# A change to a kernel

A Trainium2 kernel in raw Bass. Each change is traced through the code before it is run; then its result is given, and at the end why.

## The inputs

The reference program's inputs, by name, type and shape:

~~~text
x: float32 [64, 32, 512]
itok_B_3_7: int32 [64]
itok_B_2_6: int32 [64]
L0_cond_weight: float32 [8, 512, 512]
L0_ffn_gate: float32 [8, 16]
L0_ffn_kernel: float32 [512, 512]
L0_ffn_bias: float32 [512]
L0_ffn_lora_A: float32 [16, 32, 512]
L0_ffn_lora_B: float32 [16, 512, 32]
L0_ffn_lora_A_shared: float32 [32, 512]
L0_ffn_lora_B_shared: float32 [512, 32]
L1_cond_W_gate: float32 [1376, 512]
L1_cond_W_up: float32 [1376, 512]
L1_cond_W_down: float32 [512, 1376]
L1_cond_A_gate: float32 [1, 16, 16, 512]
L1_cond_B_gate: float32 [1, 16, 1376, 16]
L1_cond_A_up: float32 [1, 16, 16, 512]
L1_cond_B_up: float32 [1, 16, 1376, 16]
L1_cond_A_down: float32 [1, 16, 16, 1376]
L1_cond_B_down: float32 [1, 16, 512, 16]
L1_ffn_W: float32 [512, 512]
L1_ffn_b: float32 [512]
L1_ffn_A: float32 [64, 512]
L1_ffn_B: float32 [512, 64]
L1_ffn_gate_w: float32 [4, 512]
L1_ffn_gate_b: float32 [4]
~~~

## The kernel

This version passes the check below. Parts that the changes do not touch are left out, as marked.

~~~python
from contextlib import ExitStack
import numpy as np
import concourse.bass as bass
from concourse import mybir
F32 = mybir.dt.float32
F32R = mybir.dt.float32r
I32 = mybir.dt.int32
U32 = mybir.dt.uint32
ACT = mybir.ActivationFunctionType
ALU = mybir.AluOpType
AX = mybir.AxisListType
P = 128
ITEMS, ITEM_T, D = 64, 32, 512
TOKENS = ITEMS * ITEM_T
C = D // P
N_COND = 8
GROUPS, N_LORA, RANK0 = 8, 16, 32
BI = 4
BT = BI * ITEM_T
NBLK = (ITEMS + N_COND * (BI - 1)) // BI
SLOTS = NBLK * BI
F = 1376
NF = -(-F // P)
N_ADP, RANK1 = 16, 16
GI = P // RANK1
GT = GI * ITEM_T
RANKS = (8, 16, 32, 64)
RMAX = RANKS[-1]
NR = len(RANKS)
RS = RMAX + NR
LINKS = 9 + NR
TB = 512
NTB = TOKENS // TB
# ... lines 34 to 36 left out
RING = 4
AHEAD = 3
W_EVERY = TOKENS // BT // N_COND
GPB = TB * GROUPS // TOKENS
R2 = GPB * RANK0
STAB = 3 * P
FIX = 3 * D
NBIN = N_ADP
# ... lines 45 to 53 stand in the diff
CONST_AT = {}
_at = 0
for _k, _w in CONST_W.items():
# ... lines 57 to 62 stand in the diff
    def put(name, a):
        a = np.asarray(a, np.float32)
        a = a.reshape(a.shape[0], -1)
        c[:a.shape[0], CONST_AT[name]:CONST_AT[name] + a.shape[1]] = a
    p = np.arange(P)[:, None]
    put("ident", np.eye(P))
    put("group_mask", p % R2 // RANK0 == np.arange(TB)[None] // (TOKENS // GROUPS))
    put("delta", p % RANK0 == np.arange(RANK0)[None])
    put("ones", np.ones((P, P)))
    put("before", np.arange(ITEMS)[:, None] < np.arange(ITEMS)[None])
    put("item_no", np.broadcast_to(np.arange(ITEMS)[:, None], (ITEMS, P)))
    put("adapter_no", np.broadcast_to(np.arange(N_ADP), (P, N_ADP)))
    put("adapter_eighth", np.broadcast_to(np.arange(N_COND) / N_COND, (P, N_COND)))
    put("fours", np.broadcast_to(BI * np.arange(ITEMS // BI), (P, ITEMS // BI)))
    put("slot_no", np.broadcast_to(np.arange(SLOTS), (P, SLOTS)))
    put("dummy", np.broadcast_to(ITEMS + np.arange(SLOTS), (P, SLOTS)))
    put("quadrant", p // ITEM_T == np.arange(BI)[None])
    put("row_in_item", p % ITEM_T)
    put("own_group", np.arange(ITEMS)[:, None] // GI == np.arange(GROUPS)[None])
# ... lines 82 to 93 left out
def two_layers(nc, a, out):
    with ExitStack() as ctx:
        base = -(-nc.sbuf_base // 64) * 64
        top = {"at": base}
        def sb(name, shape, dt, at=None):
            size = 4 * int(np.prod(shape[1:]))
            if at is None:
                at = top["at"]
                top["at"] = at + -(-size // 32) * 32
            return nc.alloc_sbuf_tensor_at(name, list(shape), dt, offset=at)
        def pair(name, shape, at=None):
# ... lines 105 to 111 left out
        const = sb("const", [P, CONST_N], F32)
# ... lines 113 to 125 left out
        xs_hi = sb("xs_t_hi", [P, AHEAD, C, BI, ITEM_T], F32R, at=xt_at)
        xs_lo = sb("xs_t_lo", [P, AHEAD, C, BI, ITEM_T], F32R, at=xt_at + AHEAD * 4 * D)
# ... lines 128 to 134 left out
        h0 = sb("h0", [P, RING, D], F32)
# ... lines 136 to 179 left out
        w_hi = sb("cond_w_hi", [P, N_COND, C * D], F32R)
        w_at = top["at"]
        w_raw = sb("cond_w_raw", [P, N_COND, C * D], F32)
# ... lines 183 to 188 left out
        ids1 = sb("ids1", [P, GROUPS], I32)
        ids1f = sb("ids1f", [P, GROUPS], F32)
        item_at = sb("item_at", [1, SLOTS], I32)
        idx_s = sb("idx_s", [P, NBLK], U32)
        blk_w = sb("blk_w", [1, SLOTS], I32)
# ... lines 194 to 198 left out
        onehot1 = sb("onehot1", [ITEMS, N_ADP], F32)
        rank1 = sb("rank1", [ITEMS, N_ADP], F32)
        count1 = sb("count1", [P, N_ADP], F32)
        miss = sb("miss", [P, 2, N_ADP], F32)
        upto = sb("upto", [P, 2, N_ADP], F32)
        below = sb("below", [P, 2, N_ADP], F32)
# ... lines 205 to 210 left out
        step_z = sb("step_z", [P, NBIN], F32)
        step_h = sb("step_h", [P, NBIN], F32)
        from_z = sb("from_z", [P, NBIN], F32)
        filler = sb("filler", [P, NBIN], F32)
        passed = sb("passed", [P, NBIN], F32)
        first4 = sb("first4", [P, NBIN], F32, at=step_at)
# ... lines 217 to 225 stand in the diff
        nblk = sb("nblk", [ITEMS, N_COND], F32)
        earlier = sb("earlier_n", [ITEMS, N_COND, N_COND], F32)
# ... lines 228 to 233 stand in the diff
        empty = sb("empty", [P, SLOTS], F32)
        dummy = sb("dummy_s", [P, SLOTS], F32)
        item_s = sb("item_s", [P, SLOTS], F32)
        sel_s = sb("sel_s", [P, NBLK, BI], F32)
        row_s = sb("row_s", [P, NBLK], F32)
        key = sb("key", [ITEMS, N_COND], F32)
# ... lines 240 to 249 left out
        gsel = sb("gsel", [P, 4, GROUPS * RANK0], F32, at=gsel_at)
        g_lo = sb("gsel_lo", [P, 4, GROUPS * RANK0], F32R, at=gsel_at)
        g_hi = sb("gsel_hi", [P, 4, GROUPS * RANK0], F32R, at=gsel_at + 4 * 4 * GROUPS * RANK0)
# ... lines 253 to 293 left out
        soft = sb("soft", [P, 12, SUB, NR], F32)
        assert top["at"] <= w_end
        psD = psum("psD", [P, 4, TB])
        psT = psum("psT", [P, TB])
        psG = psum("psG", [P, TB])
        psU = psum("psU", [P, TB])
# ... lines 300 to 305 stand in the diff
        def cst(name, rows=P):
            return const[0:rows, CONST_AT[name]:CONST_AT[name] + CONST_W[name]]
        def sixteen(rows=P):
# ... lines 309 to 315 stand in the diff
            gsel_f sh_hi_s g_hi_s la_hi_s la_lo_s lb_hi_s lb_lo_s sh_lo_s g_lo_s
            kern_ps kfold_s kern_f kern_hi kern_lo aeff_ps beff_ps aeff_done beff_even beff_odd
            w_hi_s w_lo_s xs_hi xs_lo c_ps c_out0 c_out1 c_st0 c_st1 c_st2 c_st3
            wf_hi_s wf_lo_s
            h0_in0 h0_in1 h0t_ps h0t_hi h0t_lo ae_s be_s ae_l be_l t0_ps t0_m t0_hi t0_lo x1_ps x1_f x1_hi_s x1_lo_s
            fix_in at_ps at_hi_s at_lo_s tg_ps tg_m tg_hi_s tg_lo_s bd_hi_s bd_lo_s
# ... lines 322 to 325 left out
        S = {n: sem(n) for n in names}
# ... lines 327 to 329 left out
        def alone(eng):
            eng.wait_ge(S["const_in"], 16)
        def last(fc, before=0):
            return isinstance(fc, int) and fc == NF - 1 - before
# ... lines 334 to 342 left out
        def item_cols(eng, b):
            _, at = nc.values_load_multi_w_load_instructions(item_at[0:1, b * BI:b * BI + BI], engines=[eng.engine],
                                                             min_val=0, max_val=TOKENS - ITEM_T)
            return at
        def block_cols(eng, t):
            cols = []
            for b in range(TB // BT * t, TB // BT * (t + 1)):
                _, at = nc.values_load_multi_w_load_instructions(item1_at[0:1, b * BI:b * BI + BI], engines=[eng.engine],
                                                                 min_val=0, max_val=TOKENS - ITEM_T)
                cols += at
            return cols
# ... lines 354 to 357 left out
        def multiplied(eng, blocks=NBLK):
            eng.wait_ge(S["c_ps"], blocks)
# ... lines 360 to 362 left out
        def ae_of(t):
            return a_eff[:, :, t * R2:t * R2 + R2].unsqueeze(2).broadcast_to([P, C, 2, R2])
        def doubled(ae):
            return ae[:].rearrange("p c (k n) -> p c k n", k=2)
        def tokens_of(t):
            return slice(t * TB, t * TB + TB)
# ... lines 369 to 396 stand in the diff
            sp.dma_start(lora_b[:], a["lora_b"]).then_inc(S["lora_b_in"], 16)
            multiplied(sp)
            scattered(sp)
            h0_rows = h0_dram[0:TOKENS, :].rearrange("(t s p) d -> t p s d", s=SUB, p=P)
            def load_h0(t):
# ... lines 402 to 404 left out
            def load_gu(fc, n):
                sp.wait_ge(S["gu_hi_s"], n)
                sp.wait_ge(S["gu_lo_s"], n)
                sp.dma_start(gu_raw[:], a["gu"][bass.ds(fc, 1), :, :].rearrange("f p n -> (f p) n")
# ... lines 409 to 414 left out
            def load_second():
# ... lines 416 to 418 left out
                sp.dma_start(wf_raw[:], a["wf"]).then_inc(S["late_in"], 16)
                sp.dma_start(ra_raw[:], a["ra"]).then_inc(S["late_in"], 16)
                sp.dma_start(rb_raw[0:RMAX], a["rb"]).then_inc(S["late_in"], 16)
                sp.dma_start(rb_raw[RMAX:2 * RMAX], a["rb"]).then_inc(S["late_in"], 16)
            def body(t):
                def load(fc, j, par):
# ... lines 425 to 429 left out
                    sp.dma_start(dn_raw[:], a["dn"][bass.ds(fc, 1), :, :].rearrange("f p n -> (f p) n")
# ... lines 431 to 443 left out
        @block.gpsimd
        def _(pool):
            def low(dst, x, hi, s):
                pool.tensor_tensor(dst, x, hi, ALU.subtract).then_inc(s, 1)
            def scatter(b):
# ... lines 449 to 454 stand in the diff
                scatter(b)
            multiplied(pool)
            pool.wait_ge(S["idx_tab_ready"], 2)
            def fixed(t):
                pool.wait_ge(S["at_ps"], NGT * t)
                pool.wait_ge(S["bd_hi_s"], t)
                pool.wait_ge(S["bd_lo_s"], t)
                for k, dst in enumerate((fix_a, fix_b)):
                    for g in range(NGT):
                        pool.indirect_dma_start(dst[:, g, :], None, fix_rows,
                                                bass.IndirectOffsetOnAxis(idx_fix[:, NGT * t + g, k:k + 1], 0)
                                                ).then_inc(S["fix_in"], 16)
            def rows(t, fc, par, n):
                pool.tensor_copy(idx_row[:, par, :].unsqueeze(2), idx_tab[:, NGT * t:NGT * t + NGT, bass.ds(fc, 1)]
# ... lines 469 to 488 left out
            def body(t):
                def step(fc, j, par):
# ... lines 491 to 494 left out
                    low(dn_lo[:, par, :], dn_raw[:], dn_hi[:, par, :], S["dn_lo_s"])
# ... lines 496 to 500 left out
                    if isinstance(fc, int) and fc == 0:
                        pool.wait_ge(S["bd_hi_s"], t + 1)
                        low(bd_lo[:], fix_b[:], bd_hi[:], S["bd_lo_s"])
                    if last(fc, 1) and t < NTB - 1:
                        fixed(t + 1)
                chunks(pool, step, 1, 2)
            fixed(0)
            for t in range(NTB):
                open_block(t)
# ... lines 510 to 532 stand in the diff
                act.wait_ge(S["c_ps"], b + 1)
# ... lines 534 to 551 stand in the diff
                if b + AHEAD < NBLK:
                    high_xs(b + AHEAD)
                if b % W_EVERY == 0 and b // W_EVERY + 2 < N_COND:
                    high_w(b // W_EVERY + 2)
                if b == NBLK - AHEAD:
                    act.wait_ge(S["lora_a_in"], 16)
                    multiplied(act, 16)
                    high(la_hi[:], lora_a[:], S["la_hi_s"])
            act.wait_ge(S["gsel_f"], 1)
            high(g_hi[:], gsel[:], S["g_hi_s"])
            multiplied(act)
            act.wait_ge(S["lora_b_in"], 16)
            high(lb_hi[:], lora_b[:], S["lb_hi_s"])
            for j in range(2):
                act.wait_ge(S["aeff_ps"], j + 1)
                act.activation(a_eff[:, 2 * j:2 * j + 2, :],
                               (psG if j == 0 else psU)[:].rearrange("p (c n) -> p c n", c=2), ACT.Copy
# ... lines 569 to 572 left out
            for j in range(NTB // 2):
                act.wait_ge(S["beff_ps"], j + 1)
                act.activation(b_eff[:, 2 * j, :], psD[0:R2, j, :], ACT.Copy).then_inc(S["beff_even"], 1)
# ... lines 576 to 629 left out
            def body(t):
                taken, placed = [], []
                def step(fc, j, par):
# ... lines 633 to 648 left out
                    act.activation(silu[:], psG[:], ACT.Silu).then_inc(S["silu_s"], 1)
# ... lines 650 to 655 left out
                    if first and t == 2:
                        act.wait_ge(S["late_in"], 64)
# ... lines 658 to 684 left out
            for t in range(NTB):
# ... lines 686 to 688 left out
                act.activation(scores[0:RMAX, :], psX[0:RMAX, :], ACT.Copy).then_inc(S["r_sb"], 1)
# ... lines 690 to 692 left out
                high(r64_hi[:], r64[:], S["xa_hi"])
# ... lines 694 to 696 left out
        def _(dve):
            def low(dst, x, hi, s):
                dve.tensor_tensor(dst, x, hi, ALU.subtract).then_inc(s, 1)
            done = [0]
            def then(ins):
                done[0] += 1
                ins.then_inc(S["sort_v"], 1)
                dve.wait_ge(S["sort_v"], done[0])
            def both(one, other):
                done[0] += 1
                one.then_inc(S["sort_v"], 1)
# ... lines 708 to 720 stand in the diff
                                   .broadcast_to([ITEMS, N_COND, ITEMS // BI]),
                                   cst("fours", ITEMS).unsqueeze(1).broadcast_to([ITEMS, N_COND, ITEMS // BI]),
                                   ALU.is_gt))
            then(dve.tensor_reduce(nblk[:], over[:], AX.X, ALU.add))
            then(dve.scalar_tensor_tensor(out=key[:], in0=nblk[:], scalar=-1.0, in1=cst("adapter_eighth", ITEMS),
                                          op0=ALU.mult, op1=ALU.add))
            then(dve.tensor_tensor(ahead[:], key[:].unsqueeze(1).broadcast_to(square),
                                   key[:].unsqueeze(2).broadcast_to(square), ALU.is_lt))
            both(dve.tensor_tensor(earlier[:], nblk[:].unsqueeze(1).broadcast_to(square), ahead[:], ALU.mult),
                 dve.tensor_reduce(w_slot[:], ahead[:], AX.X, ALU.add))
            square[0] = 1
            both(dve.tensor_reduce(start[:], earlier[:], AX.X, ALU.add),
                 dve.tensor_tensor(at_slot[:], w_slot[0:1].unsqueeze(1).broadcast_to(square),
                                   cst("adapter_no", 1)[:, 0:N_COND].unsqueeze(2).broadcast_to(square), ALU.is_equal))
            both(dve.scalar_tensor_tensor(out=place[:], in0=start[:], scalar=float(BI), in1=psX[0:ITEMS, 0:N_COND],
                                          op0=ALU.mult, op1=ALU.add),
                 dve.tensor_tensor(order_n[:], at_slot[:],
                                   cst("adapter_no", 1)[:, 0:N_COND].unsqueeze(1).broadcast_to(square), ALU.mult))
            both(dve.tensor_tensor(own[:], place[:], onehot[:], ALU.mult),
                 dve.tensor_reduce(order_f[:], order_n[:], AX.X, ALU.add))
            then(dve.tensor_reduce(slot[:], own[:], AX.X, ALU.add))
            dve.tensor_copy(w_order[:], order_f[:]).then_inc(S["order_ready"], 1)
            dve.tensor_scalar(perm[:], cst("slot_no", ITEMS), slot[:], None, ALU.is_equal).then_inc(S["perm_s"], 1)
# ... lines 744 to 759 stand in the diff
                both(dve.tensor_copy(rank1[:], psU[0:ITEMS, 0:N_ADP]),
                     dve.tensor_copy(count1[:], psU[:, N_ADP:2 * N_ADP]))
            def count_bins():
                then(dve.tensor_tensor(tri[:], cst("adapter_no").unsqueeze(1).broadcast_to(across),
                                       cst("adapter_no").unsqueeze(2).broadcast_to(across), ALU.is_le))
                then(dve.tensor_scalar(miss[:, 1], count1[:], float(-BI), 0.0, ALU.add, ALU.max))
                then(dve.scalar_tensor_tensor(out=miss[:, 0], in0=miss[:, 1], scalar=float(BI), in1=count1[:],
                                              op0=ALU.add, op1=ALU.subtract))
                for k in range(2):
                    then(dve.tensor_tensor(pre[:, k], miss[:, k].unsqueeze(1).broadcast_to(across), tri[:], ALU.mult))
                then(dve.tensor_reduce(upto[:], pre[:], AX.X, ALU.add))
            def fill_bins():
                both(dve.tensor_tensor(below[:], upto[:], miss[:], ALU.subtract),
                     dve.tensor_tensor(far[:], upto[:, 0].unsqueeze(1).broadcast_to(across),
                                       upto[:, 1].unsqueeze(2).broadcast_to(across), ALU.is_lt))
                then(dve.scalar_tensor_tensor(out=cand[:], in0=far[:], scalar=FAR,
                                              in1=upto[:, 0].unsqueeze(1).broadcast_to(across),
                                              op0=ALU.mult, op1=ALU.add))
                both(dve.tensor_reduce(least[:], cand[:], AX.X, ALU.min),
# ... lines 779 to 811 left out
            def place_items():
# ... lines 813 to 818 left out
                then(dve.tensor_scalar(perm1[:], cst("slot_no", ITEMS)[:, 0:ITEMS], pos1[:], None, ALU.is_equal))
                dve.tensor_scalar(perm1_f[:], perm1[:], is_fill[:], None, ALU.mult).then_inc(S["perm1_s"], 1)
# ... lines 821 to 827 left out
            def gather_rows():
                then(dve.tensor_scalar(row_f[:], filler[:], float(N_ADP - 1), None, ALU.min))
                then(dve.tensor_tensor(row_b[:], row_f[:], cst("fill_row"), ALU.mult))
                then(dve.tensor_tensor(row_g[:], row_b[:], cst("own_row"), ALU.add))
                then(dve.tensor_reduce(idx_base[:], row_g[:].rearrange("p (g k) -> p g k", k=2), AX.X, ALU.add))
                dve.tensor_tensor(idx_tab[:], idx_base[:].unsqueeze(2).broadcast_to([P, GROUPS, NF]),
                                  cst("chunk_row").unsqueeze(1).broadcast_to([P, GROUPS, NF]), ALU.add
                                  ).then_inc(S["idx_tab_ready"], 1)
                dve.scalar_tensor_tensor(out=idx_fix[:], in0=idx_base[:].unsqueeze(2).broadcast_to([P, GROUPS, 2]),
                                         scalar=3.0, in1=cst("fix_row").unsqueeze(1).broadcast_to([P, GROUPS, 2]),
                                         op0=ALU.mult, op1=ALU.add).then_inc(S["idx_tab_ready"], 1)
            def scatter_rows():
                then(dve.tensor_copy(item_g[:], psT[:, 0:SLOTS]))
                then(dve.tensor_scalar(empty[:], psT[:, SLOTS:2 * SLOTS], -1.0, 1.0, ALU.mult, ALU.add))
                then(dve.tensor_tensor(dummy[:], empty[:], cst("dummy"), ALU.mult))
                then(dve.tensor_tensor(item_s[:], item_g[:], dummy[:], ALU.add))
                then(dve.tensor_tensor(sel_s[:], item_s[:].rearrange("p (b j) -> p b j", j=BI),
                                       cst("quadrant").unsqueeze(1).broadcast_to([P, NBLK, BI]), ALU.mult))
                then(dve.tensor_reduce(row_s[:], sel_s[:], AX.X, ALU.add))
                dve.tensor_scalar(idx_s[:], row_s[:], float(ITEM_T), cst("row_in_item"), ALU.mult, ALU.add
                                  ).then_inc(S["idx_ready"], 1)
# ... lines 849 to 856 stand in the diff
                        xs_hi[:, b % AHEAD, :, j, :], S["xs_lo"])
            def evacuate(b):
                dve.wait_ge(S["c_ps"], b + 1)
# ... lines 860 to 876 stand in the diff
                if b + AHEAD < NBLK:
                    low_xs(b + AHEAD)
                if b % W_EVERY == 0 and b // W_EVERY + 2 < N_COND:
                    low_w(b // W_EVERY + 2)
                if b == 12:
                    dve.wait_ge(S["kraw_in"], 16)
                    dve.wait_ge(S["kfold_s"], C)
                    dve.tensor_tensor(kraw[:], kfold[:], kraw[:], ALU.add).then_inc(S["kern_f"], 1)
                if b == NBLK - AHEAD:
                    dve.wait_ge(S["gate_in"], 16)
                    dve.tensor_tensor(gsel[:].rearrange("p k (g r) -> p (k g) r", r=RANK0),
                                      cst("delta").unsqueeze(1).broadcast_to([P, 4 * GROUPS, RANK0]),
                                      gate_v[:].rearrange("p k g -> p (k g)").unsqueeze(2)
                                      .broadcast_to([P, 4 * GROUPS, RANK0]), ALU.mult).then_inc(S["gsel_f"], 1)
                    dve.wait_ge(S["la_hi_s"], 1)
                    low(la_lo[:], lora_a[:], la_hi[:], S["la_lo_s"])
                if b == NBLK - AHEAD + 1:
                    dve.wait_ge(S["g_hi_s"], 1)
                    low(g_lo[:], gsel[:], g_hi[:], S["g_lo_s"])
# ... lines 896 to 902 left out
            for j in range(NTB // 2):
                dve.wait_ge(S["beff_ps"], j + 1)
                dve.tensor_copy(b_eff[:, 2 * j + 1, :], psD[R2:2 * R2, j, :]).then_inc(S["beff_odd"], 1)
# ... lines 906 to 911 left out
            def first_layer(t):
# ... lines 913 to 918 left out
                dve.tensor_tensor(r64_a[:], psX[:], cst("group_mask"), ALU.mult).then_inc(S["t0_m"], 1)
# ... lines 920 to 923 left out
                if t < NTB - 1:
                    dve.wait_ge(S["ae_s"], t + 2)
                    low(doubled(ae_lo), ae_of(t + 1), doubled(ae_hi), S["ae_l"])
# ... lines 927 to 939 left out
                else:
                    taken.extend(block_cols(dve, 0))
                    low_at(0)
                    low_bu(0, 0)
                add(2)
# ... lines 945 to 951 stand in the diff
                for g in range(NGT):
                    dve.wait_ge(S["at_hi_s"], NGT * t + g + 1)
                    low(at_lo[:, g, :], A_BANK[g][:], at_hi[:, g, :], S["at_lo_s"])
            def low_bu(par, n):
                dve.wait_ge(S["bu_hi_s"], n + 1)
                low(bu[HALF:P, par], ab[HALF:P, par, :, P:STAB], bu[HALF:P, par], S["bu_lo_s"])
# ... lines 958 to 960 left out
            def low_x1(t, at):
                for j, col in enumerate(at):
                    i = j * ITEM_T
                    dve.wait_ge(S["x1_hi_s"], TB // ITEM_T * t + j + 1)
                    low(x1_lo[:, :, i:i + ITEM_T], x_all[:, :, bass.ds(col, ITEM_T)], x1_hi[:, :, i:i + ITEM_T],
                        S["x1_lo_s"])
            def masked(dst, ps, r, t, s):
                items = TB // ITEM_T
                dve.tensor_tensor(dst.rearrange("p (i n) -> p i n", n=ITEM_T), ps.rearrange("p (i n) -> p i n", n=ITEM_T),
                                  mask1[r, t * items:t * items + items].unsqueeze(2)
                                  .broadcast_to([r.stop - r.start, items, ITEM_T]), ALU.mult).then_inc(s, 1)
# ... lines 972 to 995 left out
            def body(t):
                taken, placed = [], []
                def step(fc, j, par):
# ... lines 999 to 1013 left out
                    dve.tensor_tensor(act_f[:], psU[:], silu[:], ALU.mult).then_inc(S["act_f_s"], 1)
# ... lines 1015 to 1046 left out
            def second_layer(t):
# ... lines 1048 to 1075 left out
                for k, hi in enumerate(RANKS):
                    wide = dve.tensor_copy(mexp[:, :, lo:hi],
                                           soft[:, 10, :, k:k + 1].broadcast_to([P, SUB, hi - lo]))
                    lo = hi
                    wide.then_inc(S["mexp_s"], 1)
# ... lines 1081 to 1097 left out
        def _(pe):
            ident = cst("ident")
            def product(ps, w, x, start, stop):
                (wh, wl), (xh, xl) = w, x
                pe.matmul(ps, wh, xh, start=start, stop=False, skip_group_check=True)
                pe.matmul(ps, wh, xl, start=False, stop=False, skip_group_check=True)
                return pe.matmul(ps, wl, xh, start=False, stop=stop, skip_group_check=True)
            def stacked(ps, w, xh, xl, start, stop):
                pe.matmul(ps, w, xh, start=start, stop=False, skip_group_check=True)
                return pe.matmul(ps, w, xl, start=False, stop=stop, skip_group_check=True)
            def both(hi, lo, *ix):
                return hi[ix], lo[ix]
            al = slice(None)
            pe.wait_ge(S["const_in"], 16)
            pe.wait_ge(S["ids_f"], 1)
# ... lines 1113 to 1127 stand in the diff
                      ).then_inc(S["sort_ps2"], 1)
# ... lines 1129 to 1140 stand in the diff
                if b == 0:
                    pass
                elif b < W_EVERY * N_COND:
                    count = value(pe, e + C)
                    alone(pe)
# ... lines 1146 to 1152 stand in the diff
                    evacuated(pe, b - 4)
# ... lines 1154 to 1159 stand in the diff
                    pe.matmul(ps, xh, w[0], start=c == 0, stop=False)
                    pe.matmul(ps, xl, w[0], start=False, stop=False)
                    mm = pe.matmul(ps, xh, w[1], start=False, stop=c == C - 1)
# ... lines 1163 to 1171 stand in the diff
            for c in range(C):
                ps = (psG, psU)[c // 2][:, (c % 2) * 256:(c % 2) * 256 + 256]
                for k in range(4):
                    mm = product(ps, both(la_hi, la_lo, al, k, slice(c * P, c * P + P)),
                                 both(g_hi, g_lo, al, k, al), k == 0, k == 3)
                if c % 2:
                    mm.then_inc(S["aeff_ps"], 1)
# ... lines 1179 to 1181 left out
            for j in range(NTB // 2):
                for k in range(4):
                    mm = product(psD[:, j, :], both(g_hi, g_lo, al, k, slice(j * P, j * P + P)),
                                 both(lb_hi, lb_lo, al, k, al), k == 0, k == 3)
                mm.then_inc(S["beff_ps"], 1)
            pe.wait_ge(S["aeff_done"], 2)
            def turn_h0(t):
                pe.wait_ge(S[f"h0_in{t % 2}"], 16 * (t // 2 + 1))
                pe.wait_ge(S["t0_m"], t)
                for c in range(C):
                    for s in range(SUB):
                        mm = pe.transpose(H0_BANK[c][:, s * P:s * P + P], TOK[t % 2][:, s, c * P:c * P + P], ident)
                    mm.then_inc(S["h0t_ps"], 1)
            turn_h0(0)
            def first_layer(t):
# ... lines 1197 to 1211 left out
                for c in range(C):
                    pe.wait_ge(S["h0t_lo"], C * t + c + 1)
                    mm = product(psX[:], both(ae_hi, ae_lo, al, c, al), both(hi, lo, al, c, al), c == 0, c == C - 1)
                mm.then_inc(S["t0_ps"], 1)
# ... lines 1216 to 1235 left out
            def turn_a(t):
# ... lines 1237 to 1239 left out
                for g in range(NGT):
                    for c in range(C):
                        mm = pe.transpose(A_BANK[g][:, c * P:c * P + P], fix_a[:, g, c * P:c * P + P], ident)
                    mm.then_inc(S["at_ps"], 1)
            for t in range(NTB):
                first_layer(t)
            def ranks(t):
# ... lines 1247 to 1250 left out
                for g in range(NGT):
                    cols = slice(g * GT, g * GT + GT)
                    pe.wait_ge(S["x1_lo_s"], TB // ITEM_T * t + GI * (g + 1))
                    for c in range(C):
                        mm = product(psX[:, cols], both(at_hi, at_lo, al, g, slice(c * P, c * P + P)),
                                     both(x1_hi, x1_lo, al, c, cols), g == 0 and c == 0, c == C - 1)
                mm.then_inc(S["tg_ps"], 1)
            ranks(0)
            def body(t):
                def down(par, n, opens, closes):
# ... lines 1261 to 1263 left out
                    for g in range(NGT):
                        cols = slice(g * GT, g * GT + GT)
                        mm = stacked(psT[:, cols], ad[:, par, g * P:g * P + P], act_hi[:, par, cols],
                                     act_lo[:, par, cols], opens and g == 0, closes)
                    mm.then_inc(S["td_ps"], 1)
                    pe.wait_ge(S["dn_lo_s"], n)
                    for o in range(C):
                        mm = product(psD[:, o, :], both(dn_hi, dn_lo, al, par, slice(o * P, o * P + P)),
                                     both(act_hi, act_lo, al, par, al), opens, False)
                    mm.then_inc(S["dn_ps"], 1)
                def step(fc, j, par):
                    n = NF * t + fc
                    first = isinstance(fc, int) and fc == 0
                    def turn_down():
# ... lines 1278 to 1280 left out
                        for g in range(NGT):
                            mm = pe.transpose(psX[:, g * P:g * P + P], ab[:, par, g, 0:P], ident)
                        mm.then_inc(S["ad_ps"], 1)
# ... lines 1284 to 1301 left out
                    for k, (ps, s) in enumerate(((psG, "gate_ps"), (psU, "up_ps"))):
                        for g in range(NGT):
                            cols = slice(g * GT, g * GT + GT)
                            mm = stacked(ps[:, cols], bu[:, par, g, k * P:k * P + P], tg_hi[:, k, cols],
                                         tg_lo[:, k, cols], False, True)
                        mm.then_inc(S[s], 1)
                    if isinstance(fc, int) and fc == 1:
                        pe.wait_ge(S["td_m"], t)
                        pe.wait_ge(S["h_out0"], TB // ITEM_T * t)
                        pe.wait_ge(S["h_out1"], TB // ITEM_T * t)
# ... lines 1312 to 1322 left out
                for o in range(C):
                    for g in range(NGT):
                        cols = slice(g * GT, g * GT + GT)
                        mm = product(psD[:, o, cols], both(bd_hi, bd_lo, al, g, slice(o * P, o * P + P)),
                                     both(td_hi, td_lo, al, cols), False, True)
                    mm.then_inc(S["h_ps"], 1)
            for t in range(NTB):
                body(t)
            def routed(t):
                hi, lo = HT2[t % 2]
                pe.wait_ge(S["r_sb"], 2 * t)
                for c in range(C):
                    pe.wait_ge(S["h_lo_s"], C * t + c + 1)
                    mm = product(psX[0:RS, :], both(ra_hi, ra_lo, al, c, al), both(hi, lo, al, c, al),
                                 c == 0, c == C - 1)
                mm.then_inc(S["r_ps"], 1)
            def second_layer(t):
                hi, lo = HT2[t % 2]
                def linear(o):
                    if t:
                        pe.wait_ge(S["out_v"], C * (t - 1) + o + 1)
                    for c in range(C):
                        mm = product(psD[:, o, :], both(wf_hi, wf_lo, al, c, slice(o * P, o * P + P)),
# ... lines 1346 to 1349 left out
                for s in range(SUB):
                    mm = pe.transpose(psG[:, s * NR:(s + 1) * NR], scores[RMAX:RS, s * P:(s + 1) * P],
                                      ident[RMAX:RS, RMAX:RS])
                mm.then_inc(S["sc_ps"], 1)
# ... lines 1354 to 1357 left out
                for s in range(SUB):
                    pe.transpose(psU[0:RMAX, s * P:(s + 1) * P], mexp[:, s, :], ident).then_inc(S["mask_ps"], 1)
# ... lines 1360 to 1426 left out
~~~

## The check

Each version is built for the chip and then run in the instruction-level simulator with its race detector on. The run must end, and the outputs must be finite and agree with the reference within bounds. A version can fail by a data race, a semaphore race, a deadlock, NaN or inf, wrong values, a read of memory that it has not written, or a refusal by the build. The simulator fills memory that was never written with NaN and refuses most reads of bytes that still belong to an earlier tile.

## Change 1, to the kernel above

~~~diff
--- before.py
+++ after.py
@@ -45,9 +45,9 @@
 HALF = P // 2
 FAR = 1000.0
 CONST_W = {
-    "adapter_no": N_ADP, "adapter_eighth": N_COND, "before": ITEMS, "ones": P, "fours": ITEMS // BI,
-    "slot_no": SLOTS, "delta": RANK0, "item_no": P, "dummy": SLOTS, "quadrant": BI, "row_in_item": 1, "ident": P,
-    "own_group": GROUPS, "heads": ITEMS,
+    "adapter_eighth": N_COND, "before": ITEMS, "ones": P, "fours": ITEMS // BI, "slot_no": SLOTS, "item_no": P,
+    "adapter_no": N_ADP,
+    "quadrant": BI, "row_in_item": 1, "own_group": GROUPS, "heads": ITEMS, "dummy": SLOTS, "delta": RANK0, "ident": P,
     "group_mask": TB, "bin_end": NBIN, "half_slot": ITEMS, "own_row": NBIN, "fill_row": NBIN, "slot_of_row": 1,
     "chunk_row": NF, "fix_row": 2,
 }
@@ -57,6 +57,7 @@
     CONST_AT[_k] = _at
     _at += _w
 CONST_N = _at
+CONST_SORT = CONST_AT["quadrant"]
 CONST_EARLY = CONST_AT["group_mask"]
 def constants():
     c = np.zeros((P, CONST_N), np.float32)
@@ -217,9 +218,8 @@
         end4 = sb("end4", [P, NBIN], F32, at=step_at + 4 * NBIN)
         assert top["at"] <= nc.sbuf_usable_end
         sh_at = w_at + 6 * slot_bytes
-        sh = sb("shared", [RANK0, 2, D], F32, at=sh_at)
-        sh_lo = sb("shared_lo", [RANK0, 2, D], F32R, at=sh_at)
-        sh_hi = sb("shared_hi", [RANK0, 2, D], F32R, at=sh_at + 4 * 2 * D)
+        sh = sb("shared", [3 * RANK0, 2, D], F32, at=sh_at)
+        sh_r = sb("shared_r", [3 * RANK0, 2, D], F32R, at=sh_at + 4 * 2 * D)
         top["at"] = w_at + 5 * slot_bytes
         onehot = sb("onehot", [ITEMS, N_COND], F32)
         over = sb("over", [ITEMS, N_COND, ITEMS // BI], F32)
@@ -228,6 +228,9 @@
         start = sb("start", [ITEMS, N_COND], F32)
         place = sb("place", [ITEMS, N_COND], F32)
         own = sb("own", [ITEMS, N_COND], F32)
+        sel_g = sb("sel_g", [P, AHEAD, BI], F32)
+        row_x = sb("row_x", [P, AHEAD], F32)
+        idx_x = sb("idx_x", [P, AHEAD], U32)
         slot = sb("slot", [ITEMS, 1], F32)
         perm = sb("perm", [ITEMS, SLOTS], F32)
         item_g = sb("item_g", [P, SLOTS], F32)
@@ -300,6 +303,7 @@
         psX = psum("psX", [P, TB])
         H0_BANK = (psX, psT, psG, psU)
         A_BANK = (psG, psU)
+        X_BANK = (psX, psG, psX)
         HT0 = ((ht0_hi, ht0_lo), (ht1_hi, ht1_lo))
         HT2 = ((hta_hi, hta_lo), (htb_hi, htb_lo))
         TOK = (tok0, tok1)
@@ -309,7 +313,7 @@
             return [rows, NBIN, N_ADP]
         h0_dram = nc.dram_tensor("h0_scratch", [TOKENS + SLOTS * ITEM_T, D], F32, kind="Internal").ap()
         fix_rows = a["fix"].rearrange("n (k d) -> (n k) d", k=3)
-        names = """ids0_in const_in shared_in gate_in small_in ids1_in lora_a_in lora_b_in kraw_in late_in
+        names = """ids0_in const_in ends_in shared_in idx_x_ready xg_in0 xg_in1 xg_in2 xg_ps gate_in small_in ids1_in lora_a_in lora_b_in kraw_in late_in
             w_in0 w_in1 w_in2 w_in3 w_in4 w_in5 w_in6 w_in7
             ids_f sort_v perm_s item_w_s sort_ps1 sort_ps2 sort_ps3 order_ready item_ready blk_ready idx_ready
             ids1_f sel1_ps onehot1_s count1_ps perm1_s pos1_ps item1_ready mask1_ready idx_tab_ready x_all_in
@@ -369,28 +373,35 @@
         @block.sync
         def _(sp):
             sp.dma_start(ids0[:], a["ids0"]).then_inc(S["ids0_in"], 16)
-            sp.dma_start(const[:, 0:CONST_EARLY], a["const"][:, 0:CONST_EARLY]).then_inc(S["const_in"], 16)
-            sp.dma_start(sh[:], a["shared"]).then_inc(S["shared_in"], 16)
-            for t in range(NTB):
+            for k in range(3):
+                sp.dma_start(sh[k * RANK0:k * RANK0 + RANK0], a["shared"]).then_inc(S["shared_in"], 16)
+            def load_x(t):
                 sp.dma_start(x_all[:, :, tokens_of(t)], a["x_t"][t].rearrange("p (c n) -> p c n", c=C)
                              ).then_inc(S["x_all_in"], 16)
+            load_x(0)
             def load_w(k):
                 e = sp.value_load(w_order[0:1, k:k + 1], min_val=0, max_val=N_COND - 1)
                 sp.dma_start(w_raw[:, k, :], a["cond_w"][bass.ds(e, 1), :, :].rearrange("e p n -> (e p) n")
                              ).then_inc(S[f"w_in{k}"], 16)
             sp.wait_ge(S["order_ready"], 1)
-            for k in range(3):
-                load_w(k)
+            load_w(0)
+            for t in range(1, NTB):
+                load_x(t)
+            load_w(1)
+            load_w(2)
             sp.dma_start(kraw[:], a["kern"]).then_inc(S["kraw_in"], 16)
             sp.dma_start(gate_v[:], a["gate"]).then_inc(S["gate_in"], 16)
             sp.wait_ge(S["kern_ps"], C)
             sp.wait_ge(S["blk_ready"], 1)
             sp.wait_ge(S["idx_ready"], 1)
+            sp.wait_ge(S["xg_ps"], AHEAD)
             for k in range(3, N_COND):
                 sp.wait_ge(S["w_hi_s"], split_w(k - 3))
                 load_w(k)
             sp.dma_start(const[:, CONST_EARLY:], a["const"][:, CONST_EARLY:]).then_inc(S["small_in"], 16)
             sp.dma_start(bias[:], a["bias"]).then_inc(S["small_in"], 16)
+            wide = slice(CONST_AT["adapter_no"], CONST_SORT)
+            sp.dma_start(const[ITEMS:P, wide], a["const"][ITEMS:P, wide]).then_inc(S["small_in"], 16)
             sp.wait_ge(S["kern_f"], 1)
             sp.dma_start(lora_a[:], a["lora_a"]).then_inc(S["lora_a_in"], 16)
             multiplied(sp, 16)
@@ -449,6 +460,10 @@
                 ring = b % RING
                 pool.indirect_dma_start(h0_dram, bass.IndirectOffsetOnAxis(idx_s[:, b:b + 1], 0), h0[:, ring, :], None
                                         ).then_inc(S[f"c_st{ring}"], 16)
+            pool.wait_ge(S["idx_x_ready"], 1)
+            for b in range(AHEAD):
+                pool.indirect_dma_start(h0[:, b, :], None, a["x"], bass.IndirectOffsetOnAxis(idx_x[:, b:b + 1], 0)
+                                        ).then_inc(S[f"xg_in{b}"], 16)
             pool.wait_ge(S["idx_ready"], 1)
             for b in range(NBLK):
                 evacuated(pool, b)
@@ -510,23 +525,28 @@
                 body(t)
         @block.scalar
         def _(act):
-            def high(dst, x, s):
-                act.activation(dst, x, ACT.Copy).then_inc(s, 1)
+            def high(dst, x, s, n=1):
+                act.activation(dst, x, ACT.Copy).then_inc(s, n)
+            act.dma_start(const[0:ITEMS, 0:CONST_SORT], a["const"][0:ITEMS, 0:CONST_SORT]).then_inc(S["const_in"], 16)
             act.dma_start(ids1[:], a["ids1"]).then_inc(S["ids1_in"], 16)
-            act.wait_ge(S["shared_in"], 16)
-            high(sh_hi[:], sh[:], S["sh_hi_s"])
+            act.dma_start(const[:, CONST_SORT:CONST_EARLY], a["const"][:, CONST_SORT:CONST_EARLY]
+                          ).then_inc(S["ends_in"], 16)
+            act.wait_ge(S["shared_in"], 48)
+            high(sh_r[:], sh[:], S["sh_hi_s"])
             def folded(c):
                 act.wait_ge(S["kern_ps"], c + 1)
                 act.activation(kfold[:, c, :], psD[:, c, :], ACT.Copy).then_inc(S["kfold_s"], 1)
-            folded(0)
-            folded(1)
             def high_w(e):
                 act.wait_ge(S[f"w_in{e}"], 16)
                 high(w_hi[:, e, :], w_raw[:, e, :], S["w_hi_s"])
-            def high_xs(b, at=None):
-                at = at or item_cols(act, b)
-                if b >= AHEAD:
-                    act.wait_ge(S["c_ps"], b - AHEAD + 1)
+            def high_xg(b):
+                act.wait_ge(S["xg_ps"], b + 1)
+                for k in range(2):
+                    high(xs_hi[:, b, 2 * k:2 * k + 2].rearrange("p c j n -> p (c j n)"),
+                         X_BANK[b][:, k * 2 * P:(k + 1) * 2 * P], S["xs_hi"], 2)
+            def high_xs(b):
+                at = item_cols(act, b)
+                act.wait_ge(S["c_ps"], b - AHEAD + 1)
                 for j in range(BI):
                     high(xs_hi[:, b % AHEAD, :, j, :], x_all[:, :, bass.ds(at[j], ITEM_T)], S["xs_hi"])
             def evacuate(b):
@@ -534,18 +554,22 @@
                 if b >= RING:
                     act.wait_ge(S[f"c_st{b % RING}"], 16 * (b // RING))
                 act.activation(h0[:, b % RING, :], psD[:, b % 4, :], ACT.Copy).then_inc(S["c_out0"], 1)
+            def high_w0(c):
+                high(w_hi[:, 0, c * D:c * D + D], w_raw[:, 0, c * D:c * D + D], S["w_hi_s"])
+            folded(0)
+            folded(1)
+            act.wait_ge(S["w_in0"], 16)
+            high_w0(0)
+            high_xg(0)
+            for c in range(1, C):
+                high_w0(c)
+            folded(2)
+            high_xg(1)
+            folded(3)
+            high_xg(2)
+            high_w(1)
             act.wait_ge(S["item_ready"], 1)
-            cols = item_cols(act, 0), item_cols(act, 1)
-            folded(2)
-            folded(3)
             act.wait_ge(S["x_all_in"], 16 * NTB)
-            high_xs(0, cols[0])
-            high_xs(1, cols[1])
-            act.wait_ge(S["w_in0"], 16)
-            for c in range(C):
-                high(w_hi[:, 0, c * D:c * D + D], w_raw[:, 0, c * D:c * D + D], S["w_hi_s"])
-            high_xs(2)
-            high_w(1)
             for b in range(NBLK):
                 if b % 2 == 0:
                     evacuate(b)
@@ -708,13 +732,9 @@
                 then(other)
             dve.wait_ge(S["ids0_in"], 16)
             then(dve.tensor_copy(ids0f[:], ids0[:]))
-            dve.wait_ge(S["sh_hi_s"], 1)
-            low(sh_lo[:], sh[:], sh_hi[:], S["sh_lo_s"])
             dve.wait_ge(S["const_in"], 16)
             dve.tensor_scalar(onehot[:], cst("adapter_no", ITEMS)[:, 0:N_COND], ids0f[:], None, ALU.is_equal
                               ).then_inc(S["ids_f"], 1)
-            dve.wait_ge(S["ids1_in"], 16)
-            dve.tensor_copy(ids1f[:], ids1[:]).then_inc(S["ids1_f"], 1)
             square = [ITEMS, N_COND, N_COND]
             dve.wait_ge(S["sort_ps1"], 1)
             then(dve.tensor_tensor(over[:], psX[0:ITEMS, N_COND:2 * N_COND].unsqueeze(2)
@@ -744,16 +764,28 @@
             then(dve.scalar_tensor_tensor(out=own_w[:], in0=w_slot[:], scalar=float(1 - N_COND), in1=onehot[:],
                                           op0=ALU.add, op1=ALU.mult))
             dve.tensor_reduce(item_w[:], own_w[:], AX.X, ALU.add).then_inc(S["item_w_s"], 1)
+            dve.wait_ge(S["ids1_in"], 16)
+            dve.tensor_copy(ids1f[:], ids1[:]).then_inc(S["ids1_f"], 1)
+            dve.wait_ge(S["ends_in"], 16)
+            dve.wait_ge(S["sort_ps2"], 1)
+            then(dve.tensor_tensor(sel_g[:], psT[:, 0:AHEAD * BI].rearrange("p (b j) -> p b j", j=BI),
+                                   cst("quadrant").unsqueeze(1).broadcast_to([P, AHEAD, BI]), ALU.mult))
+            then(dve.tensor_reduce(row_x[:], sel_g[:], AX.X, ALU.add))
+            dve.tensor_scalar(idx_x[:], row_x[:], float(ITEM_T), cst("row_in_item"), ALU.mult, ALU.add
+                              ).then_inc(S["idx_x_ready"], 1)
+            dve.wait_ge(S["sort_ps3"], 1)
+            dve.tensor_scalar(blk_w[:], psG[0:1, 0:SLOTS], float(N_COND - 1), None, ALU.add
+                              ).then_inc(S["blk_ready"], 1)
+            dve.wait_ge(S["sh_hi_s"], 1)
+            for k in range(2):
+                r = slice((2 - k) * RANK0, (3 - k) * RANK0)
+                low(sh_r[r, k, :], sh[r, k, :], sh_r[r, k, :], S["sh_lo_s"])
+            dve.tensor_scalar(item_at[:], psT[0:1, 0:SLOTS], float(ITEM_T), None, ALU.mult).then_inc(S["item_ready"], 1)
             dve.wait_ge(S["sel1_ps"], 1)
             then(dve.tensor_tensor(sel1[:], psU[0:ITEMS, 2 * N_ADP:2 * N_ADP + GROUPS], cst("own_group", ITEMS), ALU.mult))
             then(dve.tensor_reduce(adapter1[:], sel1[:], AX.X, ALU.add))
             dve.tensor_scalar(onehot1[:], cst("adapter_no", ITEMS), adapter1[:], None, ALU.is_equal
                               ).then_inc(S["onehot1_s"], 1)
-            dve.wait_ge(S["sort_ps2"], 1)
-            dve.tensor_scalar(item_at[:], psT[0:1, 0:SLOTS], float(ITEM_T), None, ALU.mult).then_inc(S["item_ready"], 1)
-            dve.wait_ge(S["sort_ps3"], 1)
-            dve.tensor_scalar(blk_w[:], psG[0:1, 0:SLOTS], float(N_COND - 1), None, ALU.add
-                              ).then_inc(S["blk_ready"], 1)
             across = [P, NBIN, N_ADP]
             def keep_counts():
                 dve.wait_ge(S["count1_ps"], 1)
@@ -849,8 +881,14 @@
             def low_w(e):
                 dve.wait_ge(S["w_hi_s"], split_w(e))
                 low(w_lo[:, e, :], w_raw[:, e, :], w_hi[:, e, :], S["w_lo_s"])
-            def low_xs(b, at=None):
-                at = at or item_cols(dve, b)
+            def low_xg(b):
+                for k in range(2):
+                    dve.wait_ge(S["xs_hi"], BI * b + 2 * k + 2)
+                    part = [v[:, b, 2 * k:2 * k + 2].rearrange("p c j n -> p (c j n)") for v in (xs_hi, xs_lo)]
+                    dve.tensor_tensor(part[1], X_BANK[b][:, k * 2 * P:(k + 1) * 2 * P], part[0], ALU.subtract
+                                      ).then_inc(S["xs_lo"], 2)
+            def low_xs(b):
+                at = item_cols(dve, b)
                 for j in range(BI):
                     dve.wait_ge(S["xs_hi"], BI * b + j + 1)
                     low(xs_lo[:, b % AHEAD, :, j, :], x_all[:, :, bass.ds(at[j], ITEM_T)],
@@ -860,17 +898,19 @@
                 if b >= RING:
                     dve.wait_ge(S[f"c_st{b % RING}"], 16 * (b // RING))
                 dve.tensor_copy(h0[:, b % RING, :], psD[:, b % 4, :]).then_inc(S["c_out1"], 1)
-            dve.wait_ge(S["item_ready"], 1)
-            cols = item_cols(dve, 0), item_cols(dve, 1)
-            scatter_rows()
-            keep_counts()
-            low_xs(0, cols[0])
-            low_xs(1, cols[1])
-            for c in range(C):
+            def low_w0(c):
                 dve.wait_ge(S["w_hi_s"], c + 1)
                 low(w_lo[:, 0, c * D:c * D + D], w_raw[:, 0, c * D:c * D + D], w_hi[:, 0, c * D:c * D + D], S["w_lo_s"])
-            low_xs(2)
+            scatter_rows()
+            low_w0(0)
+            low_xg(0)
+            for c in range(1, C):
+                low_w0(c)
+            low_xg(1)
+            low_xg(2)
+            keep_counts()
             low_w(1)
+            dve.wait_ge(S["item_ready"], 1)
             for b in range(NBLK):
                 if b % 2:
                     evacuate(b)
@@ -945,7 +985,7 @@
                 if t == 0:
                     find_fillers()
                 if t == 1:
-                    dve.wait_ge(S["small_in"], 32)
+                    dve.wait_ge(S["small_in"], 48)
                     place_fillers()
                 add(3)
             def low_at(t):
@@ -1113,15 +1153,6 @@
             pe.matmul(psX[0:ITEMS, 0:N_COND], cst("before", ITEMS), onehot[:], start=True, stop=True)
             pe.matmul(psX[0:ITEMS, N_COND:2 * N_COND], cst("ones", ITEMS)[:, 0:ITEMS], onehot[:],
                       start=True, stop=True).then_inc(S["sort_ps1"], 1)
-            def fold(c):
-                pe.wait_ge(S["sh_lo_s"], 1)
-                product(psD[:, c, :], both(sh_hi, sh_lo, al, 0, slice(c * P, c * P + P)),
-                        both(sh_hi, sh_lo, al, 1, al), True, True).then_inc(S["kern_ps"], 1)
-            fold(0)
-            fold(1)
-            pe.wait_ge(S["ids1_f"], 1)
-            pe.matmul(psU[0:ITEMS, 2 * N_ADP:2 * N_ADP + GROUPS], cst("heads"), ids1f[:], start=True, stop=True
-                      ).then_inc(S["sel1_ps"], 1)
             pe.wait_ge(S["perm_s"], 1)
             pe.matmul(psT[:, 0:SLOTS], cst("item_no", ITEMS), perm[:], start=True, stop=True)
             pe.matmul(psT[:, SLOTS:2 * SLOTS], cst("ones", ITEMS), perm[:], start=True, stop=True
@@ -1129,12 +1160,25 @@
             pe.wait_ge(S["item_w_s"], 1)
             pe.matmul(psG[0:1, 0:SLOTS], item_w[:], perm[:], start=True, stop=True
                       ).then_inc(S["sort_ps3"], 1)
+            pe.wait_ge(S["ends_in"], 16)
+            pe.wait_ge(S["ids1_f"], 1)
+            pe.matmul(psU[0:ITEMS, 2 * N_ADP:2 * N_ADP + GROUPS], cst("heads"), ids1f[:], start=True, stop=True
+                      ).then_inc(S["sel1_ps"], 1)
+            pe.wait_ge(S["sh_lo_s"], 2)
+            for c in range(C):
+                pe.matmul(psD[:, c, :], sh_r[:, 0, c * P:c * P + P], sh_r[:, 1, :], start=True, stop=True
+                          ).then_inc(S["kern_ps"], 1)
             pe.wait_ge(S["onehot1_s"], 1)
             pe.matmul(psU[0:ITEMS, 0:N_ADP], cst("before", ITEMS), onehot1[:], start=True, stop=True)
             pe.matmul(psU[:, N_ADP:2 * N_ADP], cst("ones", ITEMS), onehot1[:], start=True, stop=True
                       ).then_inc(S["count1_ps"], 1)
-            fold(2)
-            fold(3)
+            def turn_x(b):
+                pe.wait_ge(S[f"xg_in{b}"], 16)
+                if b == 2:
+                    pe.wait_ge(S["xs_lo"], BI)
+                for c in range(C):
+                    mm = pe.transpose(X_BANK[b][:, c * P:c * P + P], h0[:, b, c * P:c * P + P], ident)
+                mm.then_inc(S["xg_ps"], 1)
             def adapter(b):
                 return pe.value_load(blk_w[0:1, b * BI:b * BI + 1], min_val=0, max_val=N_COND - 1)
             def cond(b, e):
@@ -1146,7 +1190,8 @@
                     pe.wait_ge(S["w_lo_s"], count)
                 else:
                     pe.wait_ge(S["w_lo_s"], split_w(N_COND - 1))
-                pe.wait_ge(S["xs_lo"], BI * (b + 1))
+                if b:
+                    pe.wait_ge(S["xs_lo"], BI * (b + 1))
                 if b < C:
                     pe.wait_ge(S["kfold_s"], b + 1)
                 else:
@@ -1154,6 +1199,7 @@
                 ps = psD[:, b % 4, :]
                 for c in range(C):
                     if b == 0:
+                        pe.wait_ge(S["xs_lo"], 2 * (c // 2) + 2)
                         pe.wait_ge(S["w_lo_s"], c + 1)
                     w = [v[:, bass.ds(e, 1), c * D:(c + 1) * D].rearrange("p e n -> p (e n)") for v in (w_hi, w_lo)]
                     xh, xl = (v[:, b % AHEAD, c].rearrange("p j n -> p (j n)") for v in (xs_hi, xs_lo))
@@ -1163,9 +1209,13 @@
                 mm.then_inc(S["c_ps"], 1)
             pe.wait_ge(S["blk_ready"], 1)
             e = adapter(0)
+            turn_x(0)
+            turn_x(1)
             for b in range(NBLK):
                 after = adapter(b + 1) if b + 1 < NBLK else None
                 cond(b, e)
+                if b == 0:
+                    turn_x(2)
                 e = after
             pe.wait_ge(S["g_lo_s"], 1)
             pe.wait_ge(S["la_lo_s"], 1)
~~~

### Trace

1. The diff in order.
   - `CONST_W` is reordered and `CONST_SORT` added.
   - `sh`, `sh_lo` and `sh_hi` become `sh` and `sh_r`, each [96, 2, 512].
   - `sel_g`, `row_x` and `idx_x` join the scratch in `w_raw` slot 5.
   - `X_BANK = (psX, psG, psX)`; new semaphores `ends_in`, `idx_x_ready`, `xg_in0..2`, `xg_ps`.
   - sync: three `shared` loads, reordered `x_t` and weight loads, a wait on `xg_ps`, a third `small_in` DMA.
   - gpsimd: three gathers of `a["x"]` rows into `h0[:, 0..2]`.
   - scalar: const loads move here; `high_xg` reads PSUM instead of `x_all`.
   - vector: `idx_x`, in-place low parts of `sh_r`, `low_xg`, `small_in` 32 to 48.
   - tensor: one matmul per fold, `turn_x`, new `xs_lo` waits.

2. Constants. `const_in` covers rows 0:64 of columns up to `quadrant`. The early readers printed are `cst("before", ITEMS)`, `cst("ones", ITEMS)`, `cst("item_no", ITEMS)`, `cst("slot_no", ITEMS)`, `cst("fours", ITEMS)` and `cst("adapter_eighth", ITEMS)`, all within 64 rows. `quadrant`, `row_in_item`, `own_group`, `heads`, `dummy`, `delta` and `ident` come on `ends_in`, for which both vector and tensor wait before using them. These close.

3. Does anything read `adapter_no` on rows 64 to 127 before they land? `count_bins` does, through `cst("adapter_no")` without a row limit. The rows come with the third `small_in` DMA, and `dve.wait_ge(S["small_in"], 48)` stands before `place_fillers()` at t = 1. The call of `count_bins` is in lines left out, so this stays open. Likewise `group_mask` is read at t = 0 by the `r64_a` line, ahead of that wait.

4. Shared fold. Three DMAs give 48 and the scalar queue waits 48. `high(sh_r[:], sh[:], ...)` rounds all 96 rows. The loop then makes rows 64:96 of k = 0 low, and rows 32:64 of k = 1 low. The K = 96 contraction sums hi·hi, hi·lo and lo·hi, the same three products as before. `sh_lo_s` rises to 2 and the tensor queue waits 2. Inputs start in the same quadrant. The values are right.

5. Scratch life. NBLK = (64 + 24) // 4 = 22 and SLOTS = 88. The new scratch is 64 + 32 + 32 = 128 bytes, a small growth. `idx_x` sits in slot 5, and `sp.wait_ge(S["xg_ps"], AHEAD)` precedes `load_w(3)` and so `load_w(5)`; `xg_ps` = 3 follows all three `xg_in` waits, hence the gathers are done. `sh` and `sh_r` sit from slot 6, guarded by `kern_ps` = 4. Closed.

6. Gather indices. Slots 0 to 11 take `psT` item numbers, selected by quadrant, times 32 plus `row_in_item`: at most 63 × 32 + 31 = 2047. An empty slot gives item 0, which is in range. `idx_x_ready` orders the table before the gather, and `xg_in{b}` orders each gather before `turn_x(b)`.

7. Is `h0` overwritten too soon? `evacuate(0)` waits `c_ps` ≥ 1, which follows `turn_x(0)` in tensor order. `evacuate(2)` waits 3, after `turn_x(2)`, issued after `cond(0)`. Matmuls complete in program order by the Trainium skill's tensor page, so these reads have ended.

8. Could the new order hang? Tensor: `turn_x(0)`, `turn_x(1)`, `cond(0)`, `turn_x(2)`. Scalar: folded 0 and 1, first quarter of w0, `high_xg(0)`, other quarters, folded 2, `high_xg(1)`, folded 3, `high_xg(2)`. Vector: `low_w0(0)`, `low_xg(0)` waiting `xs_hi` 2 and 4, three `low_w0`, `low_xg(1)` waiting 6 and 8, `low_xg(2)` waiting 10 and 12. `cond(0)` needs `w_lo_s` 4, `xs_lo` 4 and `kfold_s` 1, all available without `turn_x(2)`. Sync waits for `xg_ps` 3 only after weights 0 to 2 are issued. No cycle. At b = 3, `high_xs` takes `xs_hi` from 12 to 16 and `low_xs(3)` waits 13 to 16; at b = 21 the last wait is 88.

9. Bank reuse. `turn_x(0)` writes `psX`, last read by the vector `place` instruction, which precedes `idx_x_ready`. `turn_x(1)` writes `psG`, last read for `blk_w`, and the tensor queue has waited `blk_ready`. `turn_x(2)` rewrites `psX` after `xs_lo` ≥ 4, which means both halves of `low_xg(0)` have ended, and each followed its `xs_hi` increment. Tensor against reader is closed.

10. Do two readers meet in one bank? Scalar runs `for k in range(2): high(..., X_BANK[b][:, k * 2 * P:(k + 1) * 2 * P], S["xs_hi"], 2)`. At b = 0, k = 0 reads columns 0:256 of `psX` on all partitions and raises `xs_hi` to 2. With no wait between, k = 1 reads columns 256:512 of the same 2 KiB bank. Vector is released by `dve.wait_ge(S["xs_hi"], BI * b + 2 * k + 2)`, which is 2 at k = 0, and subtracts from columns 0:256 of that bank. Nothing orders it against scalar's k = 1 read: that read increments to 4, which vector awaits only for its own k = 1. The columns differ, but bank and all four quadrants coincide. The Trainium skill's PSUM page says ScalarE and VectorE reads in one bank and quadrant collide, even with disjoint columns.

11. Does another line separate them? `low_w0(0)` before it waits for `w_hi_s` 1, raised before `high_xg(0)`, so it sets only a lower bound on vector. At b = 1 the pattern repeats in `psG` with `xs_hi` 6, and at b = 2 in `psX` with 10. By contrast `b_eff` splits a bank between the engines at partitions 0:64 and 64:128, in different quadrants, and `low_at` waits for the whole bank's high part.

12. Weighing. Order of values, slots and semaphores closes; steps 3 and 10 remain. Step 3 rests on unseen lines. Step 10 is unordered on the printed code at the first gathered block. The forecast is a PSUM bank conflict between scalar and vector reads in `high_xg` and `low_xg`, with the reservation that two reads alone might be let through by the detector.

Verdict before the run: it fails with a data race (chance of passing: 42 in 100).

### Result

The version failed with a data race.

~~~text
PsumBankConflict: PSUM bank conflict (core 0): DVE READ(psX) and the earlier Activation READ(psX) both use PSUM bank 7, partitions 0-31, and nothing orders them: the earlier instruction is Activation instruction #9 and engine DVE is only synchronized with Activation instructions through #8.
Prior Instruction I-1624 : ACT Activation out=[dt.float32r@xs_t_hi_63_set+256:[[1536, 128], [1, 256]]] in=[dt.float32@psX_set+256:[[512, 128], [1, 256]], 0, 1, 0] func=ActivationFunctionType.Copy  update:S[xs_hi]+=2
Current Instruction I-5491 : DVE TensorTensor out=[dt.float32r@xs_t_lo_64_set:[[1536, 128], [1, 256]]] in=[dt.float32@psX_set:[[512, 128], [1, 256]], dt.float32r@xs_t_hi_63_set:[[1536, 128], [1, 256]]] op=AluOpType.subtract  update:S[xs_lo]+=2
~~~

## Trying a fix

Step 10 found this fault. The Activation read of `psX` from column 256, with `update:S[xs_hi]+=2`, is `high_xg(0)` at k = 1, instruction #9. The DVE read from column 0 is `low_xg(0)` at k = 0, synchronized only through #8, since its wait stops at `xs_hi` 2. Both use bank 7.

~~~diff
--- before.py
+++ after.py
@@ -884,5 +884,5 @@
             def low_xg(b):
                 for k in range(2):
-                    dve.wait_ge(S["xs_hi"], BI * b + 2 * k + 2)
+                    dve.wait_ge(S["xs_hi"], BI * (b + 1))
                     part = [v[:, b, 2 * k:2 * k + 2].rearrange("p c j n -> p (c j n)") for v in (xs_hi, xs_lo)]
                     dve.tensor_tensor(part[1], X_BANK[b][:, k * 2 * P:(k + 1) * 2 * P], part[0], ALU.subtract
~~~

Both vector reads of each gathered block now wait for `xs_hi` 4, 8 or 12, so both scalar reads of that bank have ended; this covers `psX` twice and `psG` once. `high_xg` waits only for `xg_ps`, and `turn_x(2)` needs only `xs_lo` 4, so no cycle appears. Counts stay the same. The remaining risk is a fault hidden behind this one: the third `small_in` DMA or an early reader of `adapter_no` rows 64 to 127 in left-out lines. Chance of passing: 76 in 100.

The patched version passed the check.

The run confirms the cure in the simulator; the patched version was not run on a chip. It gives up the overlap of vector's first half with scalar's second, which was the fault, and leaves the k = 1 wait redundant. The forecast's "`turn_x(2)` needs only `xs_lo` 4" is false: it also waits for `xg_in2` 16, which the gather supplies, so the absence of a cycle stands. The feared faults from left-out lines did not show.

## Why change 1 failed

The rule comes from the message and from the Trainium skill's PSUM page: ScalarE and VectorE must not access one bank and quadrant at once, two reads and disjoint columns included. Before the change `high_xs` and `low_xs` read `x_all` in SBUF, so they shared no PSUM bank. A chip would be harmed wherever the reads overlap: the page reports `PSUM_COLLISION` and mostly wrong data for colliding readers.

The trace in hindsight. The forecast was right, and by the real cause; steps 10 and 11 decided it and hold. Step 12's reservation that two reads "might be let through" is settled: the checker objects to two reads. Step 2's list of the early readers is incomplete: `cst("adapter_no", ITEMS)` and `cst("adapter_no", 1)` are printed too; their rows and columns lie within the `const_in` load, so its conclusion stands. Step 3 rested on left-out lines. The patched version passed with the third `small_in` DMA unchanged, so the check found no fault there. Step 11's remark on `low_at` also leans on an unprinted writer of `at_hi_s`.

To carry over. When one engine's access to a PSUM bank is split into pieces that each release another engine on the same bank and quadrant, check that every piece is ordered before or after the other engine's access, even if both only read and the columns differ. A wait for the last piece is one way to do so.
